# A change to a kernel

A Trainium2 kernel in raw Bass for eight cores. Each change is traced through the code before it is run; then its result is given, and at the end why.

## The inputs

From the reference program:

~~~python
kernel_name = 'mk_prb_d1_jaxref_2048_974eb0'
def setup_inputs(seed: int = 0):
    np.random.seed(seed)
    _w = jnp.asarray
    def _L0_attn_setup():
        import jax, jax.numpy as jnp
        import numpy as np
        NUM_HEADS = 16
        WINDOW = 128
        PERSIST = 16
        key = jax.random.key(seed)
        ks = jax.random.split(key, 6)
        B, S, D, L = (2, 2048, 2048, 512)
        sd = 1.0 / np.sqrt(D)
        sl = 1.0 / np.sqrt(L)
        return {'x': jax.random.normal(ks[0], (B, S, D), dtype=jnp.float32), 'Wq': jax.random.normal(ks[1], (D, D), dtype=jnp.float32) * sd, 'Wkv': jax.random.normal(ks[2], (D, L), dtype=jnp.float32) * sd, 'Wk': jax.random.normal(ks[3], (L, D), dtype=jnp.float32) * sl, 'Wv': jax.random.normal(ks[4], (L, D), dtype=jnp.float32) * sl, 'Wo': jax.random.normal(ks[5], (D, D), dtype=jnp.float32) * sd}
    _L0_attn_in = _L0_attn_setup()
    def _L0_ffn_setup():
        import jax, jax.numpy as jnp
        import numpy as np
        B, S, D, DFF = (4, 4096, 2048, 8192)
        CAPACITY_FACTOR = 0.5
        K = int(CAPACITY_FACTOR * S)
        key = jax.random.key(seed)
        ks = jax.random.split(key, 5)
        hidden_states = jax.random.normal(ks[0], (B, S, D), dtype=jnp.float32)
        router_weight = jax.random.normal(ks[1], (D,), dtype=jnp.float32) * 0.02
        router_bias = jnp.zeros((1,), dtype=jnp.float32)
        w1 = jax.random.normal(ks[2], (D, DFF), dtype=jnp.float32) * (1.0 / np.sqrt(D))
        b1 = jnp.zeros((DFF,), dtype=jnp.float32)
        w2 = jax.random.normal(ks[3], (DFF, D), dtype=jnp.float32) * (1.0 / np.sqrt(DFF))
        b2 = jnp.zeros((D,), dtype=jnp.float32)
        return {'hidden_states': hidden_states, 'router_weight': router_weight, 'router_bias': router_bias, 'w1': w1, 'b1': b1, 'w2': w2, 'b2': b2}
    _L0_ffn_in = _L0_ffn_setup()
    _d = {
        "L0_attn_x": _L0_attn_in["x"],
        "L0_attn_Wq": _L0_attn_in["Wq"],
        "L0_attn_Wkv": _L0_attn_in["Wkv"],
        "L0_attn_Wk": _L0_attn_in["Wk"],
        "L0_attn_Wv": _L0_attn_in["Wv"],
        "L0_attn_Wo": _L0_attn_in["Wo"],
        "L0_ffn_router_weight": _L0_ffn_in["router_weight"],
        "L0_ffn_router_bias": _L0_ffn_in["router_bias"],
        "L0_ffn_w1": _L0_ffn_in["w1"],
        "L0_ffn_b1": _L0_ffn_in["b1"],
        "L0_ffn_w2": _L0_ffn_in["w2"],
        "L0_ffn_b2": _L0_ffn_in["b2"],
    }
    _x0 = _d["L0_attn_x"]
    _d["L0_attn_x"] = jax.random.normal(jax.random.fold_in(jax.random.key(seed), 1), (16, 2048, 2048), dtype=_x0.dtype)
    del _x0
    return _d
~~~

## The kernel

This version passes the check below. Parts that the changes do not touch are left out, as marked.

~~~python
import numpy as np
import ml_dtypes
import concourse.bass as bass
import concourse.mybir as mybir
from concourse.bass_utils import run_bass_kernel_spmd
F32 = mybir.dt.float32
BF16 = mybir.dt.bfloat16
F16 = mybir.dt.float16
AF = mybir.ActivationFunctionType
ALU = mybir.AluOpType
AX = mybir.AxisListType
BF = ml_dtypes.bfloat16
NCORES = 8
BPC = 2
S = 2048
Dm = 2048
DFF = 8192
L = 512
H = 16
HD = 128
PER = 16
BLK = 512
NB = BPC * S // BLK
BPB = S // BLK
NS = BLK // 128
NIT = NS * H
N_IT = NB * NIT
FB = 1024
NFB = BPC * S // FB
FS = FB // 128
NT = BPC * S // 128
SCALE = float(1.0 / np.sqrt(HD))
BIG = 1.0e30
EPS = 1e-5
RT = 8
RS = 12
KS = 6
RB = 6
G_Q, G_KV, G_H = 0, 8, 10
N_GRP = 42
F1_ORDER = [5, 2, 3, 1, 4, 6, 7]
F1_AT = {m: i + 1 for i, m in enumerate(F1_ORDER)}
F1_BANK = {5: 0, 2: 1, 3: 2, 1: 3, 4: 4, 6: 2, 7: 0}
WS_ID = {5: 0, 2: 1, 6: 2, 7: 3, 1: 4}
W2_ID = {6: 0, 7: 1, 4: 2, 3: 3, 1: 4, 2: 5, 5: 6}
F2_ORDER = [4, 7, 3, 1, 6, 2, 5]
F2_USES = {4: 1, 7: 1, 3: 2, 1: 1, 6: 1, 2: 2, 5: 2}
NG = 4 * NFB
T_WK, T_WV, T_WO = 0, 4, 8
N_TILES = 24
def _build_masks():
    m = np.full((3, 128, 272), BIG, dtype=np.float32)
    r = np.arange(128)[:, None]
    j = np.arange(256)[None, :]
    m[0, :, :256][(j >= 128) & (j <= 128 + r)] = 0.0
    m[1, :, :256][(j <= 15) | ((j >= r + 1) & (j <= r + 128))] = 0.0
    m[2, :, :256][(j >= r + 1) & (j <= r + 128)] = 0.0
    m[2, :, 256:] = 0.0
    return m.astype(BF)
class First:
    def __init__(self):
        self.visits = []
        for pair, alone in (((0, 1), 9), ((2, 3), 3)):
            for tb in pair:
                self.visits += [(n, (tb,)) for n in range(alone)]
            self.visits += [(n, pair) for n in range(alone, N_GRP - 3)]
            for tb in pair:
                self.visits += [(n, (tb,)) for n in range(N_GRP - 3, N_GRP)]
        self.casts = [n not in [k for k, _ in self.visits[:v]]
                      for v, (n, _) in enumerate(self.visits)]
        self.pos = []
        self.begin, self.end = [], []
        for v, (n, tbs) in enumerate(self.visits):
            self.begin.append(len(self.pos))
            self.pos += [(v, n, tb) for tb in tbs]
            self.end.append(len(self.pos) - 1)
        self.first_of = {}
        self.final_of = {}
        for p, (v, n, tb) in enumerate(self.pos):
            self.first_of.setdefault(tb, p)
            self.final_of[tb] = p
        self.ln_at = {t: t - FS for t in range(FS, 2 * FS)}
        self.ln_at.update({t: 19 + 4 * (t - 2 * FS) for t in range(2 * FS, NT)})
        self.ln_tile = {p: t for t, p in self.ln_at.items()}
        self.ln_load = {}
        for t in range(FS + 6, NT):
            self.ln_load.setdefault(self.ln_at[t] - 3, []).append(t)
        self.w2_at = {72 + 3 * u: u for u in range(32)}
        self.owner = [("set", i) for i in range(3)]
        self.tr_slot, self.slot = {}, {}
        for t in range(FS):
            self.tr_slot[t] = len(self.owner)
            self.owner += [("gate", t), ("tr", t)]
        for p in range(len(self.pos)):
            self.slot[p] = len(self.owner)
            self.owner += [("f1", p, j) for j in range(5)]
            if p in self.ln_tile:
                t = self.ln_tile[p]
                self.tr_slot[t] = len(self.owner)
                self.owner += [("gate", t), ("tr", t)]
    def x_buffer(self, t):
        if t < FS:
            return t
        return (8, 9, 7, 4, 5, 6, 8, 9)[t - FS] if t < 2 * FS else 7
    def x_uses(self, t):
        return [i for i in range(t + 1) if self.x_buffer(i) == self.x_buffer(t)]
    def stored(self, v):
        return sum(self.casts[i] for i in range(v % 2, v + 1, 2))
    def q_stored(self, m):
        return max(p for p, (v, n, tb) in enumerate(self.pos) if tb == m // 2 and n < G_H)
class Second:
    def __init__(self):
        self.units = []
        self.index = {}
        self.ring = []
        self.ring_end = []
        self.ring_period = []
        self.first_tile = {}
        self.parts = {}
        self.nslots = {}
        self.evac = []
        self.n_evac = {"V": 0, "A": 0}
        for p in range(-1, NB + 1):
            self.period(p)
        self.slots = [(p, l) for p in range(-1, NB + 1) for l in range(self.nslots[p])]
        self.base = [(m, sl, pr) for m in range(NB - 1) for sl in range(4) for pr in range(2)]
        self.base += [(NB - 1, sl, pr) for pr in range(2) for sl in range(4)]
    def tiles(self, p, ids):
        n = len(self.ring)
        self.ring += ids
        self.ring_end += [None] * len(ids)
        self.ring_period += [p] * len(ids)
        return n
    def unit(self, key, engine, n):
        g = len(self.units)
        self.units.append(key)
        self.index[key] = g
        self.first_tile[g] = n
        self.n_evac[engine] += 1
        self.evac.append((engine, self.n_evac[engine]))
        return g
    def period(self, p):
        todo = []
        def out(m, subs):
            for sl in range(4):
                n = self.tiles(p, [T_WO + sl * 4 + r for r in range(4)])
                for s in subs:
                    g = self.unit(("wo", m, sl, s), "V", n)
                    todo.append((g, 0, 2))
                    todo.append((g, 1, 2))
                self.ring_end[n:n + 4] = [len(self.units)] * 4
        if 1 <= p < NB:
            out(p - 1, range(NS))
        if p + 1 < NB:
            for t in range(4):
                n = self.tiles(p, [T_WK + t])
                for j in range(4):
                    todo.append((self.unit(("k", p + 1, t * 4 + j), "A", n), 0, 1))
                self.ring_end[n] = len(self.units)
            for t in range(4):
                n = self.tiles(p, [T_WV + t])
                for s in range(NS):
                    todo.append((self.unit(("v", p + 1, t, s), "V", n), 0, 1))
                self.ring_end[n] = len(self.units)
        if p == NB - 1:
            out(p, (0, 1))
        if p == NB:
            out(p - 1, (2, 3))
        cost = {"wo": 8, "k": 4, "v": 4}
        if 0 <= p < NB:
            total = sum(cost[self.units[g][0]] for g, _, _ in todo)
            self.nslots[p] = NIT
            done = 0
            for part in todo:
                key = self.units[part[0]]
                c = cost[key[0]]
                first = 2 * H + 5 if key[:2] == ("wo", p) else 0
                begin = 2 * H if p == 0 else 0
                l = begin + int((done + c / 2) * (NIT - begin) / total)
                l = max(first, min(NIT - 1, l))
                self.parts.setdefault((p, l), []).append(part)
                done += c
        else:
            first = 0 if p < 0 else 4
            l = first - 1
            for part in todo:
                if part[1] == 0:
                    l += 1
                self.parts.setdefault((p, l), []).append(part)
            self.nslots[p] = l + 2
    def finished(self, slot):
        return [g for g, part, of in self.parts.get(slot, []) if part == of - 1]
def build():
    nc = bass.Bass("TRN2", target_bir_lowering=False)
    F = First()
    P = Second()
    U = P.index
    x_d = nc.dram_tensor("x", [BPC, S, Dm], F32, kind="ExternalInput").ap()
    wq_d = nc.dram_tensor("wq", [Dm, Dm], F32, kind="ExternalInput").ap()
    wkv_d = nc.dram_tensor("wkv", [Dm, L], F32, kind="ExternalInput").ap()
    wk_d = nc.dram_tensor("wk", [L, Dm], F32, kind="ExternalInput").ap()
    wv_d = nc.dram_tensor("wv", [L, Dm], F32, kind="ExternalInput").ap()
    wo_d = nc.dram_tensor("wo", [Dm, Dm], F32, kind="ExternalInput").ap()
    rw_d = nc.dram_tensor("rw", [Dm], F32, kind="ExternalInput").ap()
    rb_d = nc.dram_tensor("rb", [1], F32, kind="ExternalInput").ap()
    w1_d = nc.dram_tensor("w1", [Dm, DFF], F32, kind="ExternalInput").ap()
    b1_d = nc.dram_tensor("b1", [DFF], F32, kind="ExternalInput").ap()
    w2_d = nc.dram_tensor("w2", [DFF, Dm], F32, kind="ExternalInput").ap()
    b2_d = nc.dram_tensor("b2", [Dm], F32, kind="ExternalInput").ap()
    y_d = nc.dram_tensor("y", [BPC, S, Dm], F32, kind="ExternalOutput").ap()
    wt_d = nc.dram_tensor("wt", [N_TILES, 128, 4, 512], BF16).ap()
    w2s_d = nc.dram_tensor("w2s", [4, 7, 2, 2, 128, 4, 512], BF16).ap()
    xnT_d = nc.dram_tensor("xnT_d", [4, 128, 2, 4, 8, 128], F16).ap()
    h_d = nc.dram_tensor("h_d", [NFB, 32, 128, 2048], BF16).ap()
    q_d = nc.dram_tensor("q_d", [NFB, 128, H, 2, BLK], BF16).ap()
    kvl_d = nc.dram_tensor("kvl_d", [NFB, 128, 4, 2, BLK], BF16).ap()
    wr_d = nc.dram_tensor("wr_d", [N_GRP, 128, 2, 8, 256], BF16).ap()
    part_d = nc.dram_tensor("part_d", [NFB, 4, 128, FS, 512], F32).ap()
# ... lines 219 to 222 left out
    def att_source(t):
        if t < T_WV:
            w, r, c = wk_d, 0, t - T_WK
        elif t < T_WO:
            w, r, c = wv_d, 0, t - T_WV
        else:
            w, r, c = wo_d, (t - T_WO) % 4, (t - T_WO) // 4
        return w[r * 512:(r + 1) * 512,
                 c * 512:(c + 1) * 512].rearrange("(c p) n -> p c n", p=128)
    def group_source(n, half):
        if n < G_KV:
            w, c = wq_d, n
        elif n < G_H:
            w, c = wkv_d, n - G_KV
        else:
            w, c = w1_d, n - G_H
        return w[half * 1024:(half + 1) * 1024,
                 c * 256:(c + 1) * 256].rearrange("(c p) n -> p c n", p=128)
    _BASE = 16512
    def A(name, shape, dtype, offset):
        return nc.alloc_sbuf_tensor_at(name, shape, dtype, offset=_BASE + offset)
    id_bf = A("id_bf_sb", [128, 128], BF16, 0)
    id_h = A("id_h_sb", [128, 128], F16, 256)
# ... lines 246 to 251 left out
    b2row = A("b2row", [1, 4, 2, 256], BF16, 2752)
    s0c = A("s0c", [128, NT], F32, 6848)
    s1c = A("s1c", [128, NT], F32, 6976)
    rstd = A("rstd", [128, NT], F32, 7104)
    vareps = A("vareps", [128, NT], F32, 7232)
    mhalf = A("mhalf", [128, 1], F32, 7360)
    tgate = A("tgate", [128, NT], F32, 7392)
    gcol = A("gcol", [128, NT], F32, 7520)
    ngcol = A("ngcol", [128, NT], F32, 7648)
    bnst = [A("bnst%d" % j, [128, 24], F32, 7776 + 96 * j) for j in range(2)]
    mvar = [A("mvar%d" % j, [128, 2], F32, 7968 + 32 * j) for j in range(2)]
# ... lines 263 to 266 left out
    xT = [{m: A("xT%d_%d" % (m, j), [128, 4, 8, 128], F16, o_x[j] + 32768 + 8192 * i)
           for i, m in enumerate((6, 1, 4))} for j in range(2)]
    wraw = [A("wraw%d" % j, [128, 2, 8, 256], BF16, o_z + 114688 + 8192 * j) for j in range(2)]
    wsum = [A("wsum%d" % j, [128, 5, 8, 128], BF16, o_z + 131072 + 10240 * j)
# ... lines 271 to 289 left out
    id_f32 = A("id_f32_sb", [128, 128], F32, o_p + 768)
    ring = [A("ring%d" % j, [128, 4, 512], BF16, o_z + 4096 * j) for j in range(RT)]
    kvlatT = [A("kvlatT%d" % j, [128, 4, BLK], BF16, o_z + 32768 + 4096 * j) for j in range(2)]
    qT = [A("qT%d" % j, [128, H, BLK], BF16, o_z + 40960 + 16384 * j) for j in range(2)]
    kbuf = A("kbuf", [128, KS, H, 128], BF16, o_z + 81920)
    vper = [A("vper%d" % j, [128, Dm], BF16, o_z + 106496 + 4096 * j) for j in range(2)]
# ... lines 296 to 310 left out
    ps_f = [nc.alloc_psum_tensor("ps%d" % j, [128, 512], F32) for j in range(8)]
    ps_d, ps_s, ps_p, ps_o = ps_f[0:4], ps_f[4:6], ps_f[6], ps_f[7]
    def as_bf(ps):
        return ps[:].bitcast(BF16)
    def as_h(ps):
        return ps[:].bitcast(F16)
    def sem(name):
        return nc.alloc_semaphore(name)
# ... lines 319 to 328 left out
    l_w = [sem("l_w%d" % j) for j in range(2)]
    v_ws, t_f1, v_f1, a_f1 = sem("v_ws"), sem("t_f1"), sem("v_f1"), sem("a_f1")
    st_h = [sem("st_h%d" % j) for j in range(2)]
    l_w2, v_w2, a_w2 = sem("l_w2"), sem("v_w2"), sem("a_w2")
    st_w2, c_att = sem("st_w2"), sem("c_att")
    t_d, v_d, a_d = sem("t_d"), sem("v_d"), sem("a_d")
    l_ring = [sem("l_ring%d" % j) for j in range(RT)]
    l_q = [sem("l_q%d" % j) for j in range(2)]
    l_kvl = [sem("l_kvl%d" % j) for j in range(2)]
    l_base = [sem("l_base%d" % j) for j in range(RB)]
    st_part = [sem("st_part%d" % j) for j in range(RB)]
# ... lines 340 to 349 left out
    def x_rows(t):
        return x_d[t * 128 // S, t * 128 % S:t * 128 % S + 128, :]
    NPOS = len(F.pos)
    NV = len(F.visits)
    def f1_done(p, m):
        return 7 * p + F1_AT[m]
    A5, A2, A12, A21, A22, A11 = range(1, 7)
    V12, VY, V21, VU, V22, V11 = range(1, 7)
    def f1_event(p, i):
        return 6 * p + i
    def f1_bank(p, m):
        return ps_f[(F.slot[p] + F1_BANK[m]) % 8]
    def tr_bank(t, hf):
        return ps_f[(F.tr_slot[t] + hf) % 8]
    def wait_slot_free(e, slot):
        kind, *what = F.owner[slot]
# ... lines 366 to 377 left out
    def wait_bank_left(e, b):
        n = len(F.owner)
        wait_slot_free(e, max(i for i in range(n - 8, n) if i % 8 == b))
    def wait_results_stored(e, p):
        for j in range(2):
            e.wait_ge(st_h[j], 16 * len(range(j, p + 1, 2)))
    def wait_rows_loaded(e, t):
        e.wait_ge(l_x[F.x_buffer(t)], 16 * len(F.x_uses(t)))
    def wait_all_base_stored(e):
        for j in range(RB):
            e.wait_ge(st_part[j], 16 * len(range(j, len(P.base), RB)))
    evac_sem = {"V": v_d, "A": a_d}
    def wait_unit_evicted(e, g):
        engine, n = P.evac[g]
        e.wait_ge(evac_sem[engine], n)
    def wait_evicted(e, key):
        wait_unit_evicted(e, U[key])
    def wait_tile(e, n):
        e.wait_ge(l_ring[n % RT], 16 * (n // RT + 1))
    def f2_done(G, st, k):
        return 56 * G + 8 * st + k + 1
    def f2_added(G, st, k):
        uses = [F2_USES[m] for m in F2_ORDER]
        return 80 * G + 8 * sum(uses[:st]) + uses[st] * (k + 1)
    def f2_tile(G, st, D, ch):
        return 28 * G + 4 * st + 2 * D + ch
    S_AT = {7: 1, 1: 2, 6: 3, 2: 4, 5: 5}
    S_BUF = {7: 0, 1: 1, 6: 0, 2: 1, 5: 0}
    T_AT = {6: 1, 3: 2, 1: 3, 4: 4, 7: 5}
    WS_AT = {5: 1, 2: 1, 1: 2, 6: 3, 7: 3}
    B_ADD = [((1, 0), (1, 4), (1, 2)), ((0, 1), (1, 3), (1, 5)),
             ((0, 0), (2, 1), (2, 5)), ((1, 1), (2, 2), (3, 3))]
    def base_n(m, sl, s):
        return P.base.index((m, sl, s // 2))
    def slot_k(n):
        return n % KS
    def window(it):
        t = it // NIT % BPB * NS + it % NIT // H
        return t >= 1, t >= 2
    def columns(it):
        back, first = window(it)
        return slice(0 if back else 128, 272 if first else 256)
    def tensor_program(e):
        def setup():
            e.wait_ge(d_id, 48)
            e.wait_ge(d_small, 48)
            e.wait_ge(v_set, 1)
            e.transpose(as_bf(ps_f[0])[:, 0:16], stg_bf[:], id_bf[0:16, 0:16]).then_inc(t_set, 1)
            e.wait_ge(d_b1, 16)
            e.transpose(ps_f[1][:, 0:64], stg_f32[:], id_f32[0:64, 0:64]).then_inc(t_set, 1)
            e.matmul(ps_f[2][:, 0:1], ones_row[:], rb_sb[:], start=True,
                     stop=True).then_inc(t_set, 1)
        def transposes(t):
            e.wait_ge(a_xn, t + 1)
            src = xn0[t % 3] if t < FS else xn
            for hf in range(2):
                a = F.tr_slot[t] + hf
                if a >= 8:
                    wait_slot_free(e, a - 8)
                for c in range(8):
                    i = e.transpose(as_h(tr_bank(t, hf))[:, c * 128:(c + 1) * 128],
                                    src[:, 8 * hf + c, :], id_h[:])
                i.then_inc(t_tr, 1)
        def gate(t):
            e.wait_ge(v_tr, t + 1)
            e.wait_ge(a_tr, t + 1)
            if t == 0:
                e.wait_ge(a_set, 1)
            for c in range(16):
                src = (xr[t // FS][:, t % FS // 4, c // 8, t % 4, c % 8, :] if t < 2 * FS
                       else xnt[:, c // 8, c % 8, :])
                i = e.matmul(tr_bank(t, 0)[:, 0:1], src, rwT[:, c:c + 1],
                             start=(c == 0), stop=(c == 15))
            i.then_inc(t_gate, 1)
        def ffn1(p):
            v, n, tb = F.pos[p]
            x, T, raw, sums = xr[tb % 2], xT[tb % 2], wraw[v % 2], wsum[v % 2]
            moving = {5: x[:, 1, 1], 2: x[:, 0, 0], 3: x[:, 1, 0], 1: T[1][:],
                      4: T[4][:], 6: T[6][:], 7: x[:, 0, 1]}
            for m in F1_ORDER:
# ... lines 458 to 476 left out
                for c in range(8):
# ... lines 478 to 483 left out
                    i = e.matmul(f1_bank(p, m)[:], w, moving[m][:, :, c, :],
                                 start=(c == 0 and m not in (6, 7)), stop=(c == 7),
                                 skip_group_check=m in (6, 7))
                i.then_inc(t_f1, 1)
                t = F.ln_tile.get(p)
                if t is not None and m == 3:
# ... lines 490 to 530 left out
        def dense(g, part, parts):
# ... lines 532 to 539 left out
            if kind == "k":
# ... lines 541 to 543 left out
                if key[2] == 0:
                    e.wait_ge(l_kvl[m % 2], 16 * (m // 2 + 1))
                for c in range(4):
                    i = e.matmul(ps[:], ring[n % RT][:, c, j * 128:(j + 1) * 128],
                                 kvlatT[m % 2][:, c, :], start=(c == 0), stop=(c == 3))
            elif kind == "v":
                s = key[3]
                if s == 0:
                    wait_tile(e, n)
                for c in range(4):
                    i = e.matmul(ps[:], kvlatT[m % 2][:, c, s * 128:(s + 1) * 128],
                                 ring[n % RT][:, c, :], start=(c == 0), stop=(c == 3))
            else:
                sl, s = key[2], key[3]
                if sl == 0 and part == 0:
                    e.wait_ge(a_av, m * NIT + (s + 1) * H)
                for c in range(part * 8, part * 8 + 8):
                    if s % 2 == 0 and c % 4 == 0:
                        wait_tile(e, n + c // 4)
                    i = e.matmul(ps[:], qT[m % 2][:, c, s * 128:(s + 1) * 128],
                                 ring[(n + c // 4) % RT][:, c % 4, :],
                                 start=(c == 0), stop=(c == 15))
            if part == parts - 1:
                i.then_inc(t_d, 1)
        def scores(it):
            m, s, h = it // NIT, it % NIT // H, it % H
            b2 = it % 2
            if it % NIT == 0:
                e.wait_ge(l_q[m % 2], 16 * (m // 2 + 1))
                wait_evicted(e, ("k", m, 15))
            if it % (NIT * BPB) == 0:
# ... lines 575 to 579 left out
            back, first = window(it)
            q = qT[m % 2][:, h, s * 128:(s + 1) * 128]
            a, b = slot_k(m * NS + s + KS - 1), slot_k(m * NS + s)
            ps = ps_s[b2]
            if back and a < b:
# ... lines 585 to 607 left out
        def attend(it):
            m, s, h = it // NIT, it % NIT // H, it % H
            if it % NIT == 0:
                wait_evicted(e, ("v", m, 3, NS - 1))
            if it % (NIT * BPB) == 0:
                e.wait_ge(v_per, 2 * (m // BPB) + 2)
# ... lines 614 to 620 left out
            hs = slice(h * 128, (h + 1) * 128)
            keys = [vbuf[:, slot_k(m * NS + s + KS - 1), hs], vbuf[:, slot_k(m * NS + s), hs],
                    vper[m // BPB][:, hs]]
            seen = [0] * back + [1] + [2] * first
# ... lines 625 to 633 left out
        gate(FS - 1)
        for p in range(NPOS):
            ffn1(p)
        for p, l in P.slots:
# ... lines 638 to 649 left out
    def vector_program(e):
# ... lines 651 to 653 left out
        def norm_stats(t):
            wait_rows_loaded(e, t)
            src = xs[F.x_buffer(t)]
            for k in range(4):
                e.bn_stats(bnst[t % 2][:, k * 6:(k + 1) * 6],
                           src[:, k * 512:(k + 1) * 512]).then_inc(v_bn, 1)
            e.wait_ge(v_bn, 4 * (t + 1))
            e.bn_aggr(mvar[t % 2][:], bnst[t % 2][:]).then_inc(v_mv, 1)
            e.wait_ge(v_mv, t + 1)
            e.tensor_scalar(vareps[:, t:t + 1], mvar[t % 2][:, 1:2], EPS, None,
                            ALU.add).then_inc(v_var, 1)
        def norm_coef(t):
            e.wait_ge(g_rstd, t + 1)
            e.scalar_tensor_tensor(s1c[:, t:t + 1], mvar[t % 2][:, 0:1], -1.0,
                                   rstd[:, t:t + 1], ALU.mult, ALU.mult).then_inc(v_s, 1)
            e.tensor_scalar(s0c[:, t:t + 1], rstd[:, t:t + 1], 1.0, None,
                            ALU.add).then_inc(v_s, 1)
        def evict_tr(t):
            if t < 2 * FS:
                e.wait_ge(t_tr, 2 * t + 1)
                dst = xr[t // FS][:, t % FS // 4, 0, t % 4, :, :]
            else:
                e.wait_ge(t_tr, 2 * t + 2)
                dst = xnt[:, 0, :, :]
            e.tensor_copy(dst, as_h(tr_bank(t, 0)).rearrange("p (c n) -> p c n", n=128)
                          ).then_inc(v_tr, 1)
        def weight_sum(v, i):
            x, out = wraw[v % 2], wsum[v % 2]
            if i == 0:
                e.wait_ge(l_w[v % 2], 32 * (v // 2 + 1))
                if v >= 2:
                    e.wait_ge(t_f1, f1_done(F.end[v - 2], 7))
                e.tensor_tensor(out[:, 0:2].rearrange("q i c n -> q c i n"),
                                x[:, 0].rearrange("q c (i n) -> q c i n", i=2),
# ... lines 688 to 737 left out
        def combine(p, step):
            b = p % 2
            psm = {m: f1_bank(p, m) for m in F1_ORDER}
            if step == V12:
                e.wait_ge(t_f1, f1_done(p, 3))
                e.wait_ge(a_f1, f1_event(p, A2))
                i = e.tensor_tensor(psm[2][:], psm[3][:], m5c[:], ALU.add)
            elif step == VY:
                e.wait_ge(t_f1, f1_done(p, 1))
                if p >= 1:
                    e.wait_ge(v_f1, f1_event(p - 1, V22))
                i = e.tensor_tensor(m12[:], psm[1][:], m2c[b][:], ALU.subtract)
            elif step == V21:
                e.wait_ge(t_f1, f1_done(p, 4))
                i = e.tensor_tensor(psm[4][:], psm[4][:], m2c[b][:], ALU.add)
            elif step == VU:
                e.wait_ge(v_f1, f1_event(p, V21))
                i = e.tensor_tensor(m2c[b][:], psm[4][:], m12[:], ALU.add)
            elif step == V22:
                e.wait_ge(t_f1, f1_done(p, 6))
                i = e.tensor_tensor(psm[6][:], psm[6][:], m12[:], ALU.add)
            else:
                e.wait_ge(t_f1, f1_done(p, 7))
                e.wait_ge(v_f1, f1_event(p, VU))
                i = e.tensor_tensor(psm[7][:], m2c[b][:], psm[7][:], ALU.subtract)
# ... lines 763 to 780 left out
        weight_sum(0, 2)
        for p in range(NPOS):
            v, n, tb = F.pos[p]
            u = F.w2_at.get(p)
            after = F.ln_tile.get(p + 1)
# ... lines 786 to 807 left out
        def evict(g):
            key = P.units[g]
            kind, m = key[0], key[1]
            ps = ps_d[g % 4]
            e.wait_ge(t_d, g + 1)
            if kind == "v":
                t, s = key[2], key[3]
                if m > 0 and s == 0:
                    e.wait_ge(t_av, (m - 1) * NIT + 2 * H + 4 * t + 4)
                i = e.tensor_copy(vbuf[:, slot_k(m * NS + s), t * 512:(t + 1) * 512], ps[:])
            else:
                sl, s = key[2], key[3]
                n = base_n(m, sl, s)
                e.wait_ge(l_base[n % RB], 16 * (n // RB + 1))
                r = m * NS + s
                i = e.scalar_tensor_tensor(base[n % RB][:, s % 2, :], base[n % RB][:, s % 2, :],
                                           s0c[:, r:r + 1], ps[:], ALU.mult, ALU.add)
            i.then_inc(v_d, 1)
        def persist(b):
            sk = slot_k(b * BPB * NS)
            wait_evicted(e, ("k", b * BPB, 15))
            e.tensor_copy(kper[b][:], kbuf[:, sk, :, 0:PER]).then_inc(v_per, 1)
            wait_evicted(e, ("v", b * BPB, 3, NS - 1))
            e.wait_ge(g_zero, 2)
            e.tensor_copy(vper[b][0:PER, :], vbuf[0:PER, sk, :]).then_inc(v_per, 1)
        def mask_max(it):
            m, s = it // NIT, it % NIT // H
            t = (m % BPB) * NS + s
            cols = columns(it)
            ps = ps_s[it % 2]
            e.wait_ge(t_sc, it + 1)
            e.tensor_tensor_reduce(ps[:, cols], ps[:, cols], masks_sb[:, min(t, 2), cols],
                                   1.0, 3.0e38, ALU.add, ALU.min,
                                   negmax[it % 4][:]).then_inc(v_max, 1)
        def invert(it):
            e.wait_ge(a_exp, it + 1)
            e.reciprocal(rinv[it % 4][:], rsum[it % 4][:]).then_inc(v_inv, 1)
        def normalize(it):
            b4 = it % 4
            e.wait_ge(v_inv, it + 1)
            p = p_sb[b4][:, columns(it)]
            e.tensor_scalar(p, p, rinv[b4][:], None, ALU.mult).then_inc(v_p, 1)
        before = []
        for p, l in P.slots:
            it = p * NIT + l
            if it == 0:
                wait_results_stored(e, NPOS - 1)
                for j in range(4):
                    e.memset(p_sb[j][:, 256:384], 0.0).then_inc(v_set, 1)
# ... lines 857 to 860 left out
            before = P.finished((p, l))
            if p >= 0 and l == 0 and p % BPB == 0 and p < NB:
                persist(p // BPB)
            if p >= 0 and 0 <= it < N_IT:
# ... lines 865 to 869 left out
        def hidden_sum(G, m):
# ... lines 871 to 873 left out
            if m == 7:
# ... lines 875 to 877 left out
                else:
                    e.wait_ge(t_d, len(P.units))
                i = e.tensor_tensor(out, a12, a22, ALU.subtract)
            elif m == 1:
# ... lines 882 to 894 left out
        def add_product(G, st, k):
# ... lines 896 to 905 left out
            for i, j, sign in uses[m]:
# ... lines 907 to 917 left out
                else:
                    for b, (quad, behind, ahead) in enumerate(B_ADD):
                        if quad == (i, j) and ahead == (Q, m):
                            e.wait_ge(g_base, 32 * fb + 8 * b + k + 1)
# ... lines 922 to 931 left out
    def scalar_program(e):
        for t in range(1, FS, 2):
            e.dma_start(out=xs[t][:], in_=x_rows(t)).then_inc(l_x[t], 16)
        def setup():
            e.wait_ge(t_set, 1)
            e.copy(rwT[:], as_bf(ps_f[0])[:, 0:16]).then_inc(a_set, 1)
            e.wait_ge(t_set, 2)
            e.copy(b1T[:], ps_f[1][:, 0:64]).then_inc(a_set, 1)
            e.wait_ge(t_set, 3)
            e.activation(out=rbh[:], in_=ps_f[2][:, 0:1], func=AF.Copy,
                         scale=0.5).then_inc(a_set, 1)
# ... lines 943 to 955 left out
        def evict_tr(t):
            e.wait_ge(t_tr, 2 * t + 2)
            dst = (xr[t // FS][:, t % FS // 4, 1, t % 4, :, :] if t < 2 * FS
                   else xnt[:, 1, :, :])
            e.copy(dst, as_h(tr_bank(t, 1)).rearrange("p (c n) -> p c n", n=128)
                   ).then_inc(a_tr, 1)
        def evict_gate(t):
            e.wait_ge(t_gate, t + 1)
            e.copy(tgate[:, t:t + 1], tr_bank(t, 0)[:, 0:1]).then_inc(a_gate, 1)
        def copy_product(p, m):
            e.wait_ge(t_f1, f1_done(p, m))
            if m == 5 and p >= 1:
                e.wait_ge(v_f1, f1_event(p - 1, V12))
            elif m == 2 and p >= 2:
                e.wait_ge(v_f1, f1_event(p - 2, V11))
            dst = m5c if m == 5 else m2c[p % 2]
            e.copy(dst[:], f1_bank(p, m)[:]).then_inc(a_f1, 1)
        def result(p, i, k):
            v, n, tb = F.pos[p]
            ready, m = {(0, 1): (V12, 2), (1, 0): (VU, 4), (1, 1): (V22, 6),
                        (0, 0): (V11, 7)}[i, k]
# ... lines 977 to 980 left out
            if n < G_KV:
                ins = e.activation(out=out, in_=src, func=AF.Copy, scale=-SCALE)
            elif n < G_H:
                ins = e.copy(out, src)
            else:
                c = 2 * (n - G_H) + i
                ins = e.activation(out=out, in_=src, func=AF.Gelu_apprx_tanh,
                                   bias=b1T[:, c:c + 1])
            ins.then_inc(a_f1, 1)
        def copy_w2(u):
            e.wait_ge(l_w2, 32 * (u + 1))
            if u > 0:
                e.wait_ge(st_w2, 16 * u)
            for k in range(2):
                e.copy(w2sum[:, 5 + k].rearrange("q a h n -> q (a h) n"),
                       w2raw[:, k, :, :, k, :].rearrange("q a h n -> q (a h) n")
                       ).then_inc(a_w2, 1)
# ... lines 998 to 1007 left out
        apply_norm(FS)
        for p in range(NPOS):
            t, after = F.ln_tile.get(p), F.ln_tile.get(p + 1)
            copy_product(p, 5)
# ... lines 1012 to 1026 left out
        def evict(g):
            key = P.units[g]
            m, j = key[1], key[2]
            ps = ps_d[g % 4]
            e.wait_ge(t_d, g + 1)
            if m > 0:
                e.wait_ge(t_sc, (m - 1) * NIT + 2 * H + j + 1)
            sk = slot_k(m * NS)
            src = ps[:].rearrange("p (s n) -> p s n", n=128)
            if sk + NS <= KS:
                i = e.copy(kbuf[:, sk:sk + NS, j, :], src)
            else:
                e.copy(kbuf[:, sk:KS, j, :], src[:, 0:KS - sk, :])
                i = e.copy(kbuf[:, 0:sk + NS - KS, j, :], src[:, KS - sk:NS, :])
            i.then_inc(a_d, 1)
        def exponent(it):
            b4 = it % 4
            e.wait_ge(v_max, it + 1)
            if it >= 4:
                e.wait_ge(t_pT, it - 3)
            cols = columns(it)
            if it < 4:
                e.wait_ge(v_set, 7)
            e.activation(out=p_sb[b4][:, cols], in_=ps_s[it % 2][:, cols], func=AF.Exp,
                         bias=negmax[b4][:], scale=-1.0,
                         accum_out=rsum[b4][:]).then_inc(a_exp, 1)
        def copy_pT(it):
            e.wait_ge(t_pT, it + 1)
            if it >= 2:
                e.wait_ge(t_av, it - 1)
            back, first = window(it)
            cols = slice(0 if back else 128, 384 if first else 256)
            e.copy(pT_sb[it % 2][:, cols], as_bf(ps_p)[:, cols]).then_inc(a_pT, 1)
        def copy_out(it):
            m, s, h = it // NIT, it % NIT // H, it % H
            e.wait_ge(t_av, it + 1)
            e.copy(qT[m % 2][:, h, s * 128:(s + 1) * 128],
                   ps_o[:, 0:128]).then_inc(a_av, 1)
        before = []
        for p, l in P.slots:
            it = p * NIT + l
            for g in before:
                if P.evac[g][0] == "A":
                    evict(g)
            before = P.finished((p, l))
            if p >= 0 and 0 <= it < N_IT:
                exponent(it)
            if p >= 0 and 0 <= it - 2 < N_IT:
                copy_pT(it - 2)
            if p >= 0 and 0 <= it - 3 < N_IT:
                copy_out(it - 3)
        def load_hidden(G):
            if G == 1:
                e.wait_ge(t_av, N_IT)
                wait_all_base_stored(e)
            else:
                e.wait_ge(t_f2, f2_done(G - 2, 6, 7))
                e.wait_ge(v_S, 5 * (G - 1))
            e.dma_start(out=hT[G % 2][:].rearrange("p n i k t -> p n (i k t)"),
                        in_=h_d[G // 4, 8 * (G % 4):8 * (G % 4) + 8].rearrange("n p t -> p n t")
                        ).then_inc(l_hT[G % 2], 16)
        def store_rows(fb, i, sl):
            e.wait_ge(v_f2, f2_added(4 * fb + 3, 5 if i else 6, sl // 2 * 4 + 3))
            row = fb * FB + i * 512
            e.dma_start(out=y_d[row // S, row % S:row % S + 512, sl * 512:(sl + 1) * 512]
                        .rearrange("(s p) n -> p s n", p=128),
                        in_=acc[:, sl, 4 * i:4 * i + 4, :]).then_inc(st_y[4 * i + sl], 16)
        for G in range(NG):
            if G + 1 < NG:
                load_hidden(G + 1)
            if G % 4 == 3:
                for i in (1, 0):
                    for sl in range(4):
                        store_rows(G // 4, i, sl)
    def sync_program(e):
        def load_rows(t):
            b, uses = F.x_buffer(t), F.x_uses(t)
            if len(uses) > 1:
                e.wait_ge(a_xn, uses[-2] + 1)
            elif b == 9:
                e.wait_ge(t_set, 2)
            e.dma_start(out=xs[b][:], in_=x_rows(t)).then_inc(l_x[b], 16)
        def store_weights(v):
            e.wait_ge(l_w[v % 2], 32 * (v // 2 + 1))
            e.dma_start(out=wr_d[F.visits[v][0]], in_=wraw[v % 2][:]).then_inc(st_wr[v % 2], 16)
        def store_transposed(t):
            e.wait_ge(v_tr, t + 1)
            e.wait_ge(a_tr, t + 1)
            hf, s = (t - 2 * FS) // 4, t % 4
            e.dma_start(out=xnT_d[hf][:, :, s].rearrange("p h c n -> p h (c n)"),
                        in_=xnt[:].rearrange("p h c n -> p h (c n)")).then_inc(st_xnT, 16)
        def load_tokens(tb):
            e.wait_ge(t_f1, f1_done(F.final_of[tb - 2], 7))
            e.wait_ge(st_xnT, 16 * 2 * FS)
            for hf in range(2):
                e.dma_start(out=xr[tb % 2][:, hf], in_=xnT_d[2 * (tb - 2) + hf]
                            ).then_inc(l_xr[tb % 2], 16)
        def store_w2(u):
            Q, pair, D = u // 8, u % 8 // 2, u % 2
            e.wait_ge(v_w2, 3 * (u + 1))
            e.wait_ge(a_w2, 2 * (u + 1))
            a = pair % 2 * 2
            e.dma_start(out=w2s_d[Q, :, D, pair // 2, :, a:a + 2, :]
                        .rearrange("m p a n -> p m (a n)"),
                        in_=w2sum[:].rearrange("p m a h n -> p m (a h n)")).then_inc(st_w2, 16)
        def store_result(p):
            v, n, tb = F.pos[p]
            e.wait_ge(a_f1, f1_event(p, A11))
            if n >= G_H:
                dst = h_d[tb, n - G_H]
            elif n >= G_KV:
                j = 2 * (n - G_KV)
                dst = kvl_d[tb, :, j:j + 2].rearrange("p i k t -> p (i k t)")
            else:
                dst = q_d[tb, :, 2 * n:2 * n + 2].rearrange("p i k t -> p (i k t)")
            e.dma_start(out=dst, in_=hst[p % 2][:].rearrange("p i k t -> p (i k t)")
                        ).then_inc(st_h[p % 2], 16)
        e.dma_start(out=id_bf[:], in_=id_bf_d).then_inc(d_id, 16)
        e.dma_start(out=id_h[:], in_=id_h_d).then_inc(d_id, 16)
        for t in range(0, FS, 2):
            load_rows(t)
            if t == 0:
                e.dma_start(out=id_f32[:], in_=id_f32_d).then_inc(d_id, 16)
                e.dma_start(out=stg_f32[:], in_=b1_d.rearrange("(p c) -> p c", c=128)
                            ).then_inc(d_b1, 16)
        e.wait_ge(a_xn, 4)
        for t in range(FS, FS + 6):
            load_rows(t)
        for i in range(3):
            e.dma_start(out=masks_sb[:, i, :], in_=masks_d[i]).then_inc(d_mask, 16)
        for p in range(NPOS):
            if p in F.begin and F.casts[F.begin.index(p)]:
                store_weights(F.begin.index(p))
            for t in F.ln_load.get(p, ()):
                load_rows(t)
            t = F.ln_tile.get(p - 1)
            if t is not None and t >= 2 * FS:
                store_transposed(t)
            if p - 1 in F.w2_at:
                store_w2(F.w2_at[p - 1])
            for tb in (2, 3):
                if p == F.final_of[tb - 2] + 1:
                    load_tokens(tb)
            if p < NPOS - 1:
                store_result(p)
        def load_queries(m):
            if m >= 2:
                e.wait_ge(t_d, U["wo", m - 2, 3, NS - 1] + 1)
            e.dma_start(out=qT[m % 2][:], in_=q_d[m // 2, :, :, m % 2, :]).then_inc(l_q[m % 2], 16)
        def load_latent(m):
            if m >= 2:
                e.wait_ge(t_d, U["v", m - 2, 3, NS - 1] + 1)
            e.dma_start(out=kvlatT[m % 2][:], in_=kvl_d[m // 2, :, :, m % 2, :]).then_inc(l_kvl[m % 2], 16)
        def load_tile(n):
            if n >= RT:
                e.wait_ge(t_d, P.ring_end[n - RT])
            e.dma_start(out=ring[n % RT][:], in_=wt_d[P.ring[n]]).then_inc(l_ring[n % RT], 16)
        def load_operand(n):
            G, i = n // 28, n % 28
            if n >= RS:
                G0, i0 = (n - RS) // 28, (n - RS) % 28
                e.wait_ge(t_f2, f2_done(G0, i0 // 4, i0 // 2 % 2 * 4 + 3))
            st, D, ch = i // 4, i // 2 % 2, i % 2
            e.dma_start(out=ring2[n % RS][:],
                        in_=w2s_d[G % 4, W2_ID[F2_ORDER[st]], D, ch]
                        ).then_inc(l_ring2[n % RS], 16)
        e.wait_ge(t_f1, f1_done(F.final_of[2], 7))
        wait_results_stored(e, F.q_stored(NB - 1))
        e.wait_ge(c_att, 16 * N_TILES)
        load_latent(0)
        for n in range(RT):
            load_tile(n)
        load_queries(0)
        load_latent(1)
        store_result(NPOS - 1)
        e.wait_ge(t_f1, f1_done(NPOS - 1, 7))
        load_queries(1)
        for n in range(RT, len(P.ring)):
            p = P.ring_period[n]
            if p > P.ring_period[n - 1]:
                if p == 1:
                    wait_results_stored(e, NPOS - 1)
                    e.wait_ge(st_w2, 16 * 32)
                    e.dma_start(out=hT[0][:].rearrange("p n i k t -> p n (i k t)"),
                                in_=h_d[0, 0:8].rearrange("n p t -> p n t")
                                ).then_inc(l_hT[0], 16)
                if 2 <= p + 1 < NB:
                    load_latent(p + 1)
                if 2 <= p < NB:
                    load_queries(p)
            load_tile(n)
        e.wait_ge(t_av, N_IT)
        for n in range(28 * NG):
            load_operand(n)
        for j in range(8):
            e.wait_ge(st_y[j], 16 * NFB)
    def gpsimd_program(e):
        e.dma_start(out=stg_bf[:], in_=rw_d.rearrange("(p c) -> p c", c=128)
                    ).then_inc(d_small, 16)
        e.dma_start(out=rb_sb[:], in_=rb_d[None, :]).then_inc(d_small, 16)
        e.dma_start(out=b2row[:].rearrange("p l j n -> p (l j n)"), in_=b2_d[None, :]
                    ).then_inc(d_small, 16)
        def inverse_std(t):
            e.wait_ge(v_var, t + 1)
            e.tensor_tensor(rstd[:, t:t + 1], vareps[:, t:t + 1], mhalf[:],
                            ALU.pow).then_inc(g_rstd, 1)
        def load_group(v):
            n = F.visits[v][0]
            if v >= 2:
                e.wait_ge(v_ws, 3 * (v - 1))
                e.wait_ge(t_f1, f1_done(F.end[v - 2], 4))
                e.wait_ge(st_wr[v % 2], 16 * F.stored(v - 2))
            for half in range(2):
                src = group_source(n, half) if F.casts[v] else wr_d[n][:, half]
                e.dma_start(out=wraw[v % 2][:, half], in_=src).then_inc(l_w[v % 2], 16)
        def load_w2(u):
            if u == 0:
                e.wait_ge(a_xn, 2 * FS)
            else:
                e.wait_ge(v_w2, 3 * u)
                e.wait_ge(a_w2, 2 * u)
            for a in range(2):
                r, c = (u // 2 * 2 + a) * 256, u % 2 * 1024
                e.dma_start(out=w2raw[:, :, a].rearrange("p i h j n -> p i (h j n)"),
                            in_=w2_d[r:r + 256, c:c + 1024].rearrange("(i p) n -> p i n", p=128)
                            ).then_inc(l_w2, 16)
        e.wait_ge(v_set, 2)
        for t in range(FS + 1):
            inverse_std(t)
            if t in (2, 6):
                load_group(t // 4)
        n_cast = 0
        for p in range(NPOS):
            if p + 1 in F.ln_tile and F.ln_tile[p + 1] > FS:
                inverse_std(F.ln_tile[p + 1])
            for v in range(2, NV):
                if F.end[v - 2] == p:
                    load_group(v)
            if p + 3 in F.w2_at:
                load_w2(F.w2_at[p + 3])
            if p >= 83 and p % 3 == 2 and n_cast < N_TILES:
                e.dma_start(out=wt_d[n_cast], in_=att_source(n_cast)).then_inc(c_att, 16)
                n_cast += 1
        e.wait_ge(t_f1, f1_done(NPOS - 1, 7))
        for b in range(BPC):
            e.memset(vper[b][:], 0.0).then_inc(g_zero, 1)
        e.wait_ge(v_f1, f1_event(NPOS - 1, V11))
        e.wait_ge(a_f1, f1_event(NPOS - 1, A11))
        wait_results_stored(e, NPOS - 1)
        def load_base(n):
            m, sl, pr = P.base[n]
            if n >= RB:
                e.wait_ge(st_part[n % RB], 16 * (n // RB))
            r = (m % BPB) * BLK + pr * 256
            e.dma_start(out=base[n % RB][:],
                        in_=x_d[m // BPB, r:r + 256, sl * 512:(sl + 1) * 512]
                        .rearrange("(s p) n -> p s n", p=128)).then_inc(l_base[n % RB], 16)
        def store_part(n):
            m, sl, pr = P.base[n]
            s = m % 2 * NS + pr * 2
            wait_evicted(e, ("wo", m, sl, pr * 2 + 1))
            e.dma_start(out=part_d[m // 2, sl][:, s:s + 2, :],
                        in_=base[n % RB][:]).then_inc(st_part[n % RB], 16)
# ... lines 1290 to 1295 left out
        def load_base2(n):
            fb, b, k = n // 32, n // 8 % 4, n % 8
            (i, j), _, _ = B_ADD[b]
            if n >= 3:
                e.wait_ge(g_base, n - 2)
            else:
                e.wait_ge(a_pT, N_IT)
                e.wait_ge(t_av, N_IT)
            D, u = k // 4, i * 4 + k % 4
            e.dma_start(out=base2[n % 3][:],
                        in_=part_d[fb, 2 * D:2 * D + 2, :, u, j * 256:(j + 1) * 256]
                        .rearrange("l p n -> p l n")).then_inc(l_base2[n % 3], 16)
        def add_base2(n):
            fb, b, k = n // 32, n // 8 % 4, n % 8
            (i, j), (Q, m), _ = B_ADD[b]
            D, u = k // 4, i * 4 + k % 4
            e.wait_ge(l_base2[n % 3], 16 * (n // 3 + 1))
            e.wait_ge(v_f2, f2_added(4 * fb + Q, F2_ORDER.index(m), k))
            out = acc[:, 2 * D:2 * D + 2, u, j * 256:(j + 1) * 256]
            e.tensor_tensor(out, out, base2[n % 3][:], ALU.add).then_inc(g_base, 1)
# ... lines 1316 to 1324 left out
        def _(e):
            tensor_program(e)
        @block.vector
        def _(e):
            vector_program(e)
        @block.scalar
        def _(e):
            scalar_program(e)
        @block.sync
        def _(e):
            sync_program(e)
        @block.gpsimd
        def _(e):
            gpsimd_program(e)
    mybir.codegen_inst_isa_subclasses(nc)
    return nc
_NC_CACHE = {}
def kernel(L0_attn_x, L0_attn_Wq, L0_attn_Wkv, L0_attn_Wk, L0_attn_Wv, L0_attn_Wo,
# ... lines 1343 to 1345 left out
    weights = {
# ... lines 1347 to 1349 left out
        "wv": np.ascontiguousarray(np.asarray(L0_attn_Wv, dtype=np.float32)),
        "wo": np.ascontiguousarray(np.asarray(L0_attn_Wo, dtype=np.float32)),
        "rw": np.ascontiguousarray(np.asarray(L0_ffn_router_weight, dtype=np.float32)),
        "rb": np.ascontiguousarray(np.asarray(L0_ffn_router_bias, dtype=np.float32)),
# ... lines 1354 to 1362 left out
    for c in range(NCORES):
        d = {"x": x[c * BPC:(c + 1) * BPC]}
        d.update(weights)
        in_maps.append(d)
    res = run_bass_kernel_spmd(nc, in_maps, core_ids=list(range(NCORES)))
    return np.concatenate([r["y"] for r in res.results], axis=0)
if __name__ == "__main__":
    rng = np.random.default_rng(0)
# ... lines 1371 to 1387 left out
~~~

## The check

Each version is built for the chip and then run in the instruction-level simulator with its race detector on. The run must end, and the outputs must be finite and agree with the reference within bounds. A version can fail by a data race, a semaphore race, a deadlock, NaN or inf, wrong values, a read of memory that it has not written, or a refusal by the build. The simulator fills memory that was never written with NaN and refuses most reads of bytes that still belong to an earlier tile.

## Change 1, to the kernel above

~~~diff
--- before.py
+++ after.py
@@ -61,11 +61,9 @@
     def __init__(self):
         self.visits = []
         for pair, alone in (((0, 1), 9), ((2, 3), 3)):
-            for tb in pair:
-                self.visits += [(n, (tb,)) for n in range(alone)]
-            self.visits += [(n, pair) for n in range(alone, N_GRP - 3)]
-            for tb in pair:
-                self.visits += [(n, (tb,)) for n in range(N_GRP - 3, N_GRP)]
+            self.visits += [(n, (pair[0],)) for n in range(alone)]
+            self.visits += [(n, pair) for n in range(alone, N_GRP)]
+            self.visits += [(n, (pair[1],)) for n in range(alone)]
         self.casts = [n not in [k for k, _ in self.visits[:v]]
                       for v, (n, _) in enumerate(self.visits)]
         self.pos = []
@@ -106,8 +104,6 @@
         return [i for i in range(t + 1) if self.x_buffer(i) == self.x_buffer(t)]
     def stored(self, v):
         return sum(self.casts[i] for i in range(v % 2, v + 1, 2))
-    def q_stored(self, m):
-        return max(p for p, (v, n, tb) in enumerate(self.pos) if tb == m // 2 and n < G_H)
 class Second:
     def __init__(self):
         self.units = []
@@ -1141,6 +1137,30 @@
                 dst = q_d[tb, :, 2 * n:2 * n + 2].rearrange("p i k t -> p (i k t)")
             e.dma_start(out=dst, in_=hst[p % 2][:].rearrange("p i k t -> p (i k t)")
                         ).then_inc(st_h[p % 2], 16)
+        def load_queries(m):
+            if m >= 2:
+                e.wait_ge(t_d, U["wo", m - 2, 3, NS - 1] + 1)
+            e.dma_start(out=qT[m % 2][:], in_=q_d[m // 2, :, :, m % 2, :]).then_inc(l_q[m % 2], 16)
+        def load_latent(m):
+            if m >= 2:
+                e.wait_ge(t_d, U["v", m - 2, 3, NS - 1] + 1)
+            e.dma_start(out=kvlatT[m % 2][:],
+                        in_=kvl_d[m // 2, :, :, m % 2, :]).then_inc(l_kvl[m % 2], 16)
+        def load_tile(n):
+            if n >= RT:
+                e.wait_ge(t_d, P.ring_end[n - RT])
+            e.dma_start(out=ring[n % RT][:], in_=wt_d[P.ring[n]]).then_inc(l_ring[n % RT], 16)
+        def begin_attention():
+            e.wait_ge(t_f1, f1_done(F.final_of[2], 7))
+            wait_results_stored(e, F.final_of[0] + 1)
+            e.wait_ge(c_att, 16 * N_TILES)
+            load_latent(0)
+            load_tile(0)
+            load_tile(1)
+            load_queries(0)
+            for n in range(2, RT):
+                load_tile(n)
+            load_latent(1)
         e.dma_start(out=id_bf[:], in_=id_bf_d).then_inc(d_id, 16)
         e.dma_start(out=id_h[:], in_=id_h_d).then_inc(d_id, 16)
         for t in range(0, FS, 2):
@@ -1167,20 +1187,13 @@
             for tb in (2, 3):
                 if p == F.final_of[tb - 2] + 1:
                     load_tokens(tb)
+            if p == F.final_of[2] + 1:
+                begin_attention()
             if p < NPOS - 1:
                 store_result(p)
-        def load_queries(m):
-            if m >= 2:
-                e.wait_ge(t_d, U["wo", m - 2, 3, NS - 1] + 1)
-            e.dma_start(out=qT[m % 2][:], in_=q_d[m // 2, :, :, m % 2, :]).then_inc(l_q[m % 2], 16)
-        def load_latent(m):
-            if m >= 2:
-                e.wait_ge(t_d, U["v", m - 2, 3, NS - 1] + 1)
-            e.dma_start(out=kvlatT[m % 2][:], in_=kvl_d[m // 2, :, :, m % 2, :]).then_inc(l_kvl[m % 2], 16)
-        def load_tile(n):
-            if n >= RT:
-                e.wait_ge(t_d, P.ring_end[n - RT])
-            e.dma_start(out=ring[n % RT][:], in_=wt_d[P.ring[n]]).then_inc(l_ring[n % RT], 16)
+        store_result(NPOS - 1)
+        e.wait_ge(t_f1, f1_done(NPOS - 1, 7))
+        load_queries(1)
         def load_operand(n):
             G, i = n // 28, n % 28
             if n >= RS:
@@ -1190,17 +1203,6 @@
             e.dma_start(out=ring2[n % RS][:],
                         in_=w2s_d[G % 4, W2_ID[F2_ORDER[st]], D, ch]
                         ).then_inc(l_ring2[n % RS], 16)
-        e.wait_ge(t_f1, f1_done(F.final_of[2], 7))
-        wait_results_stored(e, F.q_stored(NB - 1))
-        e.wait_ge(c_att, 16 * N_TILES)
-        load_latent(0)
-        for n in range(RT):
-            load_tile(n)
-        load_queries(0)
-        load_latent(1)
-        store_result(NPOS - 1)
-        e.wait_ge(t_f1, f1_done(NPOS - 1, 7))
-        load_queries(1)
         for n in range(RT, len(P.ring)):
             p = P.ring_period[n]
             if p > P.ring_period[n - 1]:
~~~

### Trace

1. Hunks in order.
- `First.visits`: the pair's second block no longer runs its `alone` groups first. The order becomes `pair[0]` alone, then both together up to `N_GRP`, then `pair[1]` alone. This alters `pos`, `begin`, `end`, `casts`, `first_of`, `final_of` and `slot`, and so `wraw`/`wsum` parities, PSUM banks through `F.slot`, and every position keyed to `final_of`.
- `q_stored` is removed.
- `load_queries`, `load_latent` and `load_tile` move above the position loop. A new `begin_attention` gathers the first loads of `kvlatT`, `ring` and `qT[0]` (`l_kvl`, `l_ring`, `l_q`).
- `begin_attention()` is called in the loop at `p == F.final_of[2] + 1`, before `store_result(p)`.
- After the loop come `store_result(NPOS - 1)`, the `t_f1` wait and `load_queries(1)`. The old block is removed with its three waits: `t_f1` for `final_of[2]`, `wait_results_stored(q_stored(NB - 1))` and `c_att`.

2. Constants. `FS` = 1024/128 = 8, `NT` = 4096/128 = 32, `N_GRP` = 42, `NFB` = 4.
Old positions: tb0 0..8, tb1 9..17, pairs 18..77 (groups 9..38), tb0 78..80, tb1 81..83. So `final_of[0]` = 80 and `final_of[1]` = 83. For the second pair: 84..86, 87..89, pairs 90..161, tb2 162..164, tb3 165..167.
New positions: tb0 0..8, pairs 9..74 (33 groups, 66 positions), tb1 75..83. In the pairs, tb0 takes 9, 11, ..., 73 and tb1 takes 10, ..., 74. So `final_of[0]` = 73 and `final_of[1]` = 83. Second pair: tb2 84..86, pairs 87..164, tb3 165..167, giving `final_of[2]` = 163 and `final_of[3]` = 167. `NPOS` stays 168, while `NV` falls from 102 to 96.

3. Is the weight copy `wr_d` written before it is reread? Visits 0..41 all cast. Visits 42..50 read groups 0..8 from `wr_d`. `load_group(42)` waits for `st_wr[0]` >= 16 * `F.stored(40)` = 16 * 21, which covers even visits 0..40. `load_group(43)` waits for `st_wr[1]` >= 16 * `F.stored(41)` = 16 * 21, the odd ones. Visit 51 (group 0, odd parity) reads a row stored under even parity, but the same gpsimd queue already waited for all 21 even stores at visit 42. This closes.

4. Are block 1's tokens ready? Tiles 8..15 are at `ln_at` = `t - FS` = 0..7. Block 1 is first used at position 10, formerly 9. The order of tiles against first use holds. The token sums and the body of `ffn1` are left out, so nothing further is claimed for them.

5. PSUM slots. `owner` is rebuilt from `pos` and `ln_tile` with five slots per position plus two per tile, and `len(self.pos)` is unchanged. `ln_tile` keys are position numbers that do not depend on the visits. The bank rotation is the same sequence as before. `wait_slot_free` is left out.

6. Now the token reload. `load_tokens(tb)` is called at `if p == F.final_of[tb - 2] + 1`. For tb = 2 this was p = 81 and is now p = 74. It contains:
`e.wait_ge(t_f1, f1_done(F.final_of[tb - 2], 7))` and `e.wait_ge(st_xnT, 16 * 2 * FS)`.
The second asks for 256, which is sixteen stores of 16 each. Which stores are they, and are they issued ahead of this wait?

7. `store_transposed(t)` ends in `.then_inc(st_xnT, 16)`. The sync loop issues it through `t = F.ln_tile.get(p - 1)` with `t >= 2 * FS`. The positions come from `self.ln_at.update({t: 19 + 4 * (t - 2 * FS) ...})`, which the change leaves alone. Tile 16 is at 19 and stored in iteration p = 20. Tile 17 is stored in p = 24. A middle one, tile 23, is at 47 and stored in p = 48. Tile 29 is at 19 + 52 = 71, stored in p = 72. Tile 30 is at 75, stored in p = 76. Tile 31 is at 79, stored in p = 80.

8. By iteration 74 the stores issued are tiles 16..29, fourteen of them, so `st_xnT` can reach at most 14 * 16 = 224. The wait asks for 256. The missing 32 come from iterations 76 and 80, which lie behind the wait in the same sync program. In the old order the wait stood in iteration 81, one after the last store in iteration 80, and 256 was reachable.

9. Can something else supply the 32? In the printed lines `st_xnT` is incremented only in `store_transposed`, and that function is called only from the sync loop. `sync_program` is printed whole. The gpsimd and scalar DMA calls that are printed increment other semaphores. The first wait, `t_f1` for position 73, is an ordinary one and does not help.

10. Is iteration 74 reached? Sync needs results 0..73 to be computed. `store_result(73)` waits for `a_f1` at position 73. The weight groups come through gpsimd, whose waits at this point are on `t_f1`, `v_ws` and `st_wr`, all met by earlier iterations. `load_w2(u)` at `p + 3` = 72 needs `a_xn` >= 16, met by the early tiles. The `x` loads for later tiles sit at `ln_at[t] - 3`: for tile 30 p = 72 and for tile 31 p = 76. So nothing printed stops the program sooner.

11. The blocked sync queue also holds back `store_result(74)` and later stores, tile 31's row load in iteration 76, and `store_w2(0)`, which belongs to iteration 73 and is already issued, against `store_w2(1)` in 76, which is not. The compute engines therefore run out of work: tile 31's normalization needs its rows. No engine can raise `st_xnT`.

12. Remaining places, briefly. `begin_attention` would run at p = 164. `c_att` needs 24 copies, issued at p = 83, 86, ..., 152, so it is reachable. `wait_results_stored(e, 74)` covers groups 0..9 of tb0 at positions 0..9, and those are all that `load_queries(0)`, `load_latent(0)` and `load_latent(1)` read. For tb1, groups 0..8 now finish at 75..83, but its first reads come at period 1 after `wait_results_stored(e, NPOS - 1)`. `load_queries(1)` still follows the wait for position 167. The overlay of `ring` and `qT[0]` on block 2's tokens depends on offsets left out, and its `t_f1` wait for position 163 is kept.

13. Weighing. Step 8's wait cannot be met on any schedule: 224 against 256, with the missing increments behind it in its own queue. The order-related concerns in steps 3, 5 and 12 close or rest on unseen lines. The forecast is that the run stops with sync blocked in `load_tokens(2)` at position 74, as a deadlock.

Verdict before the run: it deadlocks (chance of passing: 3 in 100).

### Result

The version deadlocked.

~~~text
DeadlockException: Deadlock detected!
simulate(): machine quiescent with 5 timeline(s) still parked — deadlock:
  Core 0: SP waits for an instruction of its own.
  Core 0: SP is stuck at I-50465 (EventSemaphore, just before kernel.py:1118): st_xnT (Sem131) is 224 and must be >= 256. SP I-50476 (DMACopy, kernel.py:1112) would add 16, but comes 11 instructions after this wait, on the same engine; 1 more instruction would add to it.
  Core 0: PE is stuck at I-6520 (EventSemaphore, just before kernel.py:480): a_f1 (Sem142) is 458 and must be >= 462. ACT I-44002 (Activation, kernel.py:978) would add 1, but comes 1 instruction after I-44001, where ACT is stuck; 549 more instructions would add to it.
  Core 0: PL is stuck at I-52403 (EventSemaphore, just before kernel.py:1243): t_f1 (Sem140) is 542 and must be >= 544. PE I-6529 (Matmult, kernel.py:480) would add 1, but comes 9 instructions after I-6520, where PE is stuck; 633 more instructions would add to it.
  Core 0: ACT is stuck at I-44001 (EventSemaphore, just before kernel.py:978): st_h0 (Sem143) is 592 and must be >= 608. SP I-50469 (DMACopy, kernel.py:1138) would add 16, but comes 4 instructions after I-50465, where SP is stuck; 46 more instructions would add to it.
  Core 0: DVE is stuck at I-33479 (EventSemaphore, just before kernel.py:740): a_f1 (Sem142) is 458 and must be >= 464. ACT I-44002 (Activation, kernel.py:978) would add 1, but comes 1 instruction after I-44001, where ACT is stuck; 549 more instructions would add to it.
~~~

## Trying a fix

Step 8 found this: `st_xnT` is 224 against 256 because iteration 74 precedes the stores of tiles 30 and 31. `load_tokens(2)` reads `xnT_d[0]` and `xnT_d[1]`, tiles 16..23, so it needs 128; only `load_tokens(3)` needs 256.

~~~diff
--- before.py
+++ after.py
@@ -1114,5 +1114,5 @@
         def load_tokens(tb):
             e.wait_ge(t_f1, f1_done(F.final_of[tb - 2], 7))
-            e.wait_ge(st_xnT, 16 * 2 * FS)
+            e.wait_ge(st_xnT, 16 * FS * (tb - 1))
             for hf in range(2):
                 e.dma_start(out=xr[tb % 2][:, hf], in_=xnT_d[2 * (tb - 2) + hf]
~~~

Tile 23 is stored in iteration 48, so 128 is reachable at 74; block 3 still waits for 256 at 84. Later stores share the semaphore, but the single `xnt` buffer should order each store after the previous one completes. The early load follows block 0's last use. Left-out token sums and their positions remain the main risk, as does a fault later in the new order. Chance of passing: 77 in 100.

The patched version passed the check.

With change 1 kept, the run confirms that the smaller wait ends the deadlock and that the early reload brings no race or wrong value; the patched version was not run on a chip. The patch cures the fault and gives up nothing: each block waits for its own stores. That `xnt` orders the stores rests on left-out lines. Calling `load_tokens(2)` after iteration 80 is another candidate, untested and dependent on unseen token sums.

## Why change 1 failed

The deciding rule comes from the code and the message: an in-order queue cannot pass a wait for a count that can be reached only with increments that the same queue issues later. Before the change, the late end of block 0 protected the wait, since the last transposed store came one iteration ahead of it. A chip would hang as well; the Trainium skill's page on debugging hangs lists an unsatisfiable set of semaphore waits as a cause.

The trace in hindsight. The real cause was reached, and step 8 decided it. Step 7's schedule and step 9's single incrementer hold on recount.

Two statements are false. Step 1 says that the hunk alters `slot` and with it the PSUM banks. `F.slot` is built from `len(self.pos)` and `ln_tile`, which the change leaves alone, so it stays as it was, as step 5 itself finds for the bank rotation. The forecast does not rest on it.

The other is in step 11: "The compute engines therefore run out of work: tile 31's normalization needs its rows." Tile 31's place is position 79. ACT stops earlier, at position 76 (`a_f1` 458 = 6 * 76 + 2), because `st_h0` is 592 and must reach 608, which needs `store_result(74)`.

The result settles step 10: nothing stopped sync before iteration 74. The patched version keeps the new visit order and `begin_attention`, so steps 3 and 12 also hold there under this check. Steps 4, 5 and 12 left points on left-out lines open, without building on them.

To carry over. When a change reorders work so that a position derived from it, such as `final_of`, moves earlier, recount for each wait placed by that position how many of its increments the same queue has already issued, especially when those are scheduled by fixed position numbers. Check as well whether the wait asks for more than the data it guards.
